# A change to a kernel

A Trainium2 kernel in raw Bass. Each change is traced through the code before it is run; then its result is given, and at the end why.

## The kernel

This version passes the check below. Parts that the changes do not touch are left out, as marked.

~~~python
from contextlib import ExitStack
import concourse.bass as bass
from concourse import mybir
ALU = mybir.AluOpType
ACT = mybir.ActivationFunctionType
F32 = mybir.dt.float32
BF16 = mybir.dt.bfloat16
I32 = mybir.dt.int32
AX = mybir.AxisListType.X
P = 128
CREDIT = 2
DEEP = 4
EPS = 1e-5
DROPPED = -1e30
def wait_all(eng, passed, *waits):
    for sem, value in waits:
        eng.wait_ge(sem, value)
    eng.sem_inc(passed, 1)
class Steps:
    def __init__(self, eng, sem, base, passed=None):
        self.eng, self.sem, self.base, self.n, self.passed = eng, sem, base, 0, passed
    def then(self, ins):
        ins.then_inc(self.sem, 1)
        self.n += 1
        if self.passed is not None:
            wait_all(self.eng, self.passed, (self.sem, self.base + self.n))
        else:
            self.eng.wait_ge(self.sem, self.base + self.n)
def spread(ap, shape):
    return ap.to_broadcast(shape)
class Net:
    def __init__(self, nc, ctx, t, B, S, D):
        self.nc, self.t, self.B, self.S, self.D = nc, t, B, S, D
        self.T = S // P
        self.H = ctx.enter_context(nc.sbuf_tensor("H", [P, B, self.T, D], F32))
        self.kept_h = nc.dram_tensor("kept_h", [P, B, self.T, D], F32)
        self.ident = ctx.enter_context(nc.sbuf_tensor("ident", [P, P], F32))
        self.used = []
    def semaphore(self, ctx, name):
        sem = ctx.enter_context(self.nc.semaphore(name))
        self.used.append(sem)
        return sem
    def clear_semaphores(self):
        numbers = [s.num for s in self.used]
        self.used = []
        with self.nc.Block() as block:
# ... lines 47 to 68 stand in the diff
        def sem(name):
            return net.semaphore(ctx, name)
        emb = sb("t_emb", [KW + 1, NK, P])
        w = sb("w", [KW + 1, NK, D])
        absw = sb("absw", [KW, NK, D])
        wsum = sb("wsum", [KW, 1])
        ones = sb("ones", [KW, KW])
        thr = sb("thr", [KW, 3])
# ... lines 77 to 144 stand in the diff
        def _(pool):
# ... lines 146 to 165 stand in the diff
            st = Steps(dve, weff_ready, 0)
            st.then(nc.vector.scalar_tensor_tensor(absw[:], w[0:KW], -1.0, w[0:KW], ALU.mult, ALU.max))
            nc.vector.reduce_sum(wsum[:], absw[:].rearrange("p k d -> p (k d)"), axis=AX).then_inc(wsum_ready, 1)
            dve.wait_ge(scale_ready, 1)
            nw = 1.0 / (96 * D)
            st.then(nc.vector.tensor_scalar(thr[:, 0:1], sum_ps[:], nw, None, ALU.mult))
            st.then(nc.vector.tensor_scalar(thr[:, 1:2], thr[:, 0:1], 1e-8, 0.5, ALU.add, ALU.mult))
            st.then(nc.vector.tensor_scalar(thr[:, 2:3], thr[:, 1:2], -1.0, None, ALU.mult))
            st.then(nc.vector.tensor_scalar(pos[:], w[0:KW], thr[:, 1:2], thr[:, 0:1], ALU.is_gt, ALU.mult))
            st.then(nc.vector.tensor_scalar(neg[:], w[0:KW], thr[:, 2:3], thr[:, 0:1], ALU.is_lt, ALU.mult))
# ... lines 176 to 256 stand in the diff
                "stage_u0": 26, "stage_u1": 29}
MAMBA_POOL = {"inverse_rms": 6}
MAMBA_TENSOR = {"output": 1, "project_ssm": 3, "project_dt": 5, "skip": 7, "transpose": 7, "project_u0": 9, "project_u1": 11,
                "project_gate": 13}
RING = 8
POOL_LAG = 5
LOAD = 2
SLOTS = 3
ON_POOL = (0, 4, 8, 12)
def states_in_order(NS):
    return [n for n in range(NS) if n not in ON_POOL] + list(ON_POOL)
def mamba_stage(net, X, layer):
    nc, t, B, S, D, T = net.nc, net.t, net.B, net.S, net.D, net.T
    NC, NS = t["m_A_log"].shape[2:4]
    R = t["m_dtproj_w"].shape[1]
    PART = 2 * NS
    DT0 = 3 * PART
    GROUPS = NS // LOAD
    NP = len(ON_POOL)
    NV = NS - NP
    BY_VECTOR = states_in_order(NS)[:NV]
    place = {n: j for j, n in enumerate(states_in_order(NS))}
    L = layer
    with ExitStack() as ctx:
        def sb(name, shape, dt=F32):
            return ctx.enter_context(nc.sbuf_tensor(f"m{L}_{name}", shape, dt))
        def sem(name):
            return net.semaphore(ctx, f"m{L}_{name}")
        def bank(name, *shape):
            return ctx.enter_context(nc.psum_tensor(f"m{L}_{name}", [P, *shape], F32))
        w_in = sb("w_in", [P, 2 * NC * P])
        w_conv = sb("w_conv", [P, 2, NC * P])
        w_norm = sb("w_norm", [P, 1])
        w_u = sb("w_u", [P, 2, NC * P])
        w_g = sb("w_g", [P, P])
        conv_b = sb("conv_b", [P, NC])
        w_x = sb("w_x", [P, NC, P])
# ... lines 294 to 301 left out
        half = sb("half", [P, T])
        sq = sb("sq", [P, T, D])
        ssq = sb("ssq", [P, T])
        rstd = sb("rstd", [P, T])
# ... lines 306 to 315 left out
        rest = sb("rest", [DT0, S])
# ... lines 317 to 322 left out
        c_rows = [nc.dram_tensor(f"m{L}_c_rows{k}", [NP, S], F32) for k in range(2)]
# ... lines 324 to 330 left out
        Y = bank("Y", NC, S)
        dA = bank("dA", SLOTS, S)
        loaded, pads, w_step, weights_ready = sem("loaded"), sem("pads"), sem("w_step"), sem("weights_ready")
        decay_ready = sem("decay_ready")
        sq_ready, ssq_ready, var_eps, rstd_ready = sem("sq_ready"), sem("ssq_ready"), sem("var_eps"), sem("rstd_ready")
# ... lines 336 to 347 left out
        yg_ready, out_ready, x_done = sem("yg_ready"), sem("out_ready"), sem("x_done")
        pool_passed, act_passed, sp_passed = sem("pool_passed"), sem("act_passed"), sem("sp_passed")
        block = ctx.enter_context(nc.Block())
        def rows(eng, first, body):
            first()
            body(0, 0, False, True, True)
            with eng.Fori(0, B // 2 - 2) as i:
# ... lines 355 to 361 left out
        @block.sync
        def _(sp):
            sp.dma_start(w_in[:], t["m_in_w"][L]).then_inc(loaded, 16)
            for pair in range(2):
                for copy in range(2):
                    sp.dma_start(w_conv[copy * D:(copy + 1) * D, pair, :],
                                 t["m_conv_w"][L, 3 - 2 * pair - copy].partition_broadcast(D)).then_inc(loaded, 16)
# ... lines 369 to 380 left out
            def load_c(r, k):
                wait_all(sp, sp_passed, (b_stored, r * 32 + 32))
                if not (isinstance(r, int) and r == 0):
                    wait_all(sp, sp_passed, (pool_hc_ready, r * NP))
                sp.dma_start(Cs[:], c_rows[k].ap().partition_broadcast(P)).then_inc(c_loaded, 16)
            def load_b(r, k, g):
                if isinstance(r, int) and r == 0 and g < 2:
# ... lines 388 to 391 left out
                rows_of_b = b_rows[k].ap()[g * LOAD:(g + 1) * LOAD].partition_broadcast(P)
                sp.dma_start(Bs[g % 2][:], rows_of_b).then_inc(b_loaded[g % 2], 16)
            def first():
# ... lines 395 to 402 left out
            rows(sp, first, body)
        @block.gpsimd
        def _(pool):
            nc.gpsimd.memset(half[:], -0.5).then_inc(pads, 1)
            nc.gpsimd.memset(xT[:], 0.0).then_inc(pads, 1)
            pool.wait_ge(pads, 2)
            pool.sem_inc(dbu_ready, RING)
            def inverse_rms(r):
                wait_all(pool, pool_passed, (ssq_ready, r + 1))
                nc.gpsimd.tensor_scalar(rstd[:], ssq[:], 1.0 / D, EPS, ALU.mult, ALU.add).then_inc(var_eps, 1)
                pool.wait_ge(var_eps, r + 1)
                nc.gpsimd.tensor_tensor(rstd[:], rstd[:], half[:], ALU.pow).then_inc(rstd_ready, 1)
            def exact_part(r):
                pool.wait_ge(lost_ready, r + 1)
                pool.wait_ge(dt_ps_read, r * 2 + 2)
                nc.gpsimd.tensor_tensor(pos[:], pos[:], ex[:], ALU.subtract).then_inc(exact_part_ready, 1)
            def step_sizes(r, k):
                pool.wait_ge(exact_part_ready, r + 1)
                pool.wait_ge(log_ready, r + 1)
                if not (isinstance(r, int) and r == 0):
                    pool.wait_ge(da_ready, (r * NS - NS) * NC)
                nc.gpsimd.tensor_tensor(dt[k][:], pos[:], one_ex[:], ALU.add).then_inc(dt_ready, 1)
# ... lines 425 to 429 left out
            def state_input(r, k, n):
# ... lines 431 to 435 left out
                nc.gpsimd.tensor_tensor(dBu[n % RING][:], dtu[:], Bs[g % 2][:, n % LOAD, :].unsqueeze(1).to_broadcast([P, NC, S]),
                                        ALU.mult).then_inc(dbu_ready, 1)
            def times_c(r, n):
# ... lines 439 to 442 left out
                if not (isinstance(r, int) and r == 0 and j < 2):
                    pool.wait_ge(pool_summed, r * NP + (j - 1))
                nc.gpsimd.tensor_tensor(hC_pool[j % 2][:], hs[n % RING][:], Cs[:, j, :].unsqueeze(1).to_broadcast([P, NC, S]),
                                        ALU.mult).then_inc(pool_hc_ready, 1)
            def first():
# ... lines 448 to 467 left out
            rows(pool, first, body)
        @block.scalar
        def _(act):
# ... lines 471 to 477 left out
            def row(r):
                return X[:, bass.ds(r, 1)].rearrange("p a t d -> p (a t) d")
            def squares(r):
                wait_all(act, act_passed, (ssq_ready, r))
                nc.scalar.activation(sq[:], row(r), ACT.Square).then_inc(sq_ready, 1)
            def normalise(r):
                wait_all(act, act_passed, (rstd_ready, r + 1), (xT_ps_ready, r))
                for m in range(T):
                    last = nc.scalar.activation(xn[:, m], row(r)[:, m].unsqueeze(1).to_broadcast([P, 2, D]), ACT.Identity,
                                                scale=rstd[:, m:m + 1])
                last.then_inc(xn_ready, 1)
# ... lines 489 to 493 left out
            def stage(r, pieces):
                act.wait_ge(silu_done, r)
                for j in pieces:
                    act.wait_ge(proj_ready, r * 4 + (j + 1))
                    bias = conv_b[:, j:j + 1] if j < NC else 0.0
                    nc.scalar.activation(raw[:, j, :], (W0, W1)[j % 2][:], ACT.Identity, bias=bias).then_inc(staged, 1)
            def activate(r, k):
                act.wait_ge(staged, r * 4 + 4)
                if not (isinstance(r, int) and r == 0):
                    act.wait_ge(yg_ready, r - 1)
                nc.scalar.activation(ug[k][:], raw[:], ACT.Silu).then_inc(silu_done, 1)
            def high_part(r, k):
                act.wait_ge(ssm_ready, r + 1)
                act.wait_ge(dt_ps_ready, r * 2)
                if not (isinstance(r, int) and r == 0):
# ... lines 509 to 512 left out
            def middle_part(r, k):
                m, lo = slice(PART, 2 * PART), slice(2 * PART, 3 * PART)
                act.wait_ge(rest_ready, r + 1)
                nc.scalar.copy(parts[k][m, :], rest[m, :]).then_inc(mid_ready, 1)
                act.wait_ge(lo_ready, r)
                nc.scalar.copy(mid[lo, :], rest[lo, :]).then_inc(mid_tmp, 1)
# ... lines 519 to 526 left out
            def softplus_exp(r):
                act.wait_ge(abs_ready, r * 2 + 2)
                nc.scalar.activation(ex[:], ex[:], ACT.Exp, scale=-1.0).then_inc(ex_ready, 1)
            def softplus_one(r):
                act.wait_ge(ex_ready, r + 1)
                act.wait_ge(dt_ready, r)
                nc.scalar.add(one_ex[:], ex[:], 1.0).then_inc(one_ex_ready, 1)
# ... lines 534 to 537 left out
            def decays(r, k, i):
# ... lines 539 to 543 left out
                nc.scalar.activation(dA[:, i % SLOTS, :], dt[k][:, c, :], ACT.Exp, scale=decay[:, c, n:n + 1]).then_inc(da_ready, 1)
            def first():
                for r in range(2):
                    squares(r)
                    normalise(r)
# ... lines 549 to 560 left out
            def body(r, k, back, more, norm):
                for i in range(NS * NC):
# ... lines 563 to 575 left out
                    if norm and i == MAMBA_SCALAR["normalise"]:
# ... lines 577 to 593 left out
        def _(dve):
# ... lines 595 to 608 left out
            dve.sem_inc(scan_done, SCANS)
            dve.sem_inc(hc_ready, NV)
            def row(r):
                return X[:, bass.ds(r, 1)].rearrange("p a t d -> p (a t) d")
            def sum_squares(r):
                dve.wait_ge(sq_ready, r + 1)
                if not (isinstance(r, int) and r == 0):
                    dve.wait_ge(rstd_ready, r)
                nc.vector.reduce_sum(ssq[:], sq[:], axis=AX).then_inc(ssq_ready, 1)
            def remainder(r, k):
# ... lines 619 to 621 left out
                nc.vector.tensor_tensor(rest[:], W1[0:DT0, :], parts[k][:], ALU.subtract).then_inc(rest_ready, 1)
            def low_part(r, k):
                lo = slice(2 * PART, 3 * PART)
                dve.wait_ge(mid_tmp, r + 1)
                nc.vector.tensor_tensor(parts[k][lo, :], rest[lo, :], mid[lo, :], ALU.subtract).then_inc(lo_ready, 1)
# ... lines 627 to 660 left out
            def first():
# ... lines 662 to 691 left out
        def _(pe):
# ... lines 693 to 695 left out
            def transpose(r):
                pe.wait_ge(xn_ready, r + 1)
                pe.wait_ge(dt_ps_read, r * NC)
                for m in range(T):
                    last = nc.tensor.transpose(W1[:, m * P:(m + 1) * P], xn[:, m].rearrange("p a d -> p (a d)"), net.ident[:])
                last.then_inc(xT_ps_ready, 1)
            def project_u(r, c):
# ... lines 703 to 705 left out
                for pair in range(2):
                    last = nc.tensor.matmul((W0, W1)[c][:], w_u[:, pair, c * P:(c + 1) * P],
# ... lines 708 to 714 left out
            def project_ssm(r, k):
                pe.wait_ge(silu_done, r + 1)
                pe.wait_ge(staged, r * 4 + 4)
                for c in range(NC):
                    last = nc.tensor.matmul(W1[:], w_x[:, c, :], u[k][:, c, :], start=(c == 0), stop=(c == NC - 1))
# ... lines 720 to 741 left out
            def sum_state(r, n):
# ... lines 743 to 745 left out
                for c in range(NC):
                    last = nc.tensor.matmul(Y[:, c, :], net.ident[:], hC[place[n] % 2][:, c, :], start=(n == BY_VECTOR[0]),
                                            stop=False)
                last.then_inc(summed, 1)
            def sum_pool_state(r, n, c):
                j = ON_POOL.index(n)
                pe.wait_ge(pool_hc_ready, r * NP + (j + 1))
                last = nc.tensor.matmul(Y[:, c, :], net.ident[:], hC_pool[j % 2][:, c, :], start=False, stop=(n == ON_POOL[-1]))
                if c == NC - 1:
                    last.then_inc(pool_summed, 1)
            def output(r, more):
# ... lines 757 to 762 left out
                for m in range(T):
                    for c in range(NC):
                        last = nc.tensor.matmul(W0[:, m * D:(m + 1) * D], yg[:, c, m * P:(m + 1) * P], w_out[:, c, :],
                                                start=(c == 0), stop=(c == NC - 1))
                last.then_inc(out_ready, 1)
            def first():
# ... lines 769 to 811 left out
def mamba_end_stage(net, X):
    nc, t, B, S, D, T = net.nc, net.t, net.B, net.S, net.D, net.T
    G = 4 if B % 4 == 0 else 2
    GROUPS = B // G
    SHAPE = [P, G * T, D]
    with ExitStack() as ctx:
        def sb(name, shape, dt=F32):
            return ctx.enter_context(nc.sbuf_tensor(f"e_{name}", shape, dt))
        def sem(name):
            return net.semaphore(ctx, f"e_{name}")
        affine = sb("affine", [P, 3, D])
        half = sb("half", [P, G * T])
        total_x, rstd_x = sb("total_x", [P, G * T]), sb("rstd_x", [P, G * T])
        total, rstd = sb("total", [P, G * T]), sb("rstd", [P, G * T])
        sq_x, sq = sb("sq_x", SHAPE), sb("sq", SHAPE)
        v, cen, w = sb("v", SHAPE), sb("cen", SHAPE), sb("w", SHAPE)
        kept = [sb(f"kept{k}", SHAPE) for k in range(2)]
        kept_loaded = [sem(f"kept_loaded{k}") for k in range(2)]
        loaded, set_up, dve_step, pool_step = sem("loaded"), sem("set_up"), sem("dve_step"), sem("pool_step")
        sq_x_ready, ssq_ready, rstd_x_ready = sem("sq_x_ready"), sem("ssq_ready"), sem("rstd_x_ready")
        cen_ready, sq_ready, var_ready, rstd_ready = sem("cen_ready"), sem("sq_ready"), sem("var_ready"), sem("rstd_ready")
        w_ready, added, pool_passed = sem("w_ready"), sem("added"), sem("pool_passed")
        sp_passed = sem("sp_passed")
        block = ctx.enter_context(nc.Block())
        def rows(tensor, i):
            return tensor[:, bass.ds(i * G, G)].rearrange("p b t d -> p (b t) d")
        def vec(k):
            return affine[:, k, :].unsqueeze(1).to_broadcast(SHAPE)
        @block.sync
        def _(sp):
            for k, name in enumerate(("normf_w", "post_g", "post_b")):
                sp.dma_start(affine[:, k, :], t[name].partition_broadcast(P)).then_inc(loaded, 16)
            def load_kept(i, k):
                src = net.kept_h.ap()[:, bass.ds(i * G, G)].rearrange("p b t d -> p (b t) d")
                sp.dma_start(kept[k][:], src).then_inc(kept_loaded[k], 16)
            for k in range(2):
                load_kept(k, k)
            with sp.Fori(0, GROUPS // 2 - 1) as i:
                for k in range(2):
                    wait_all(sp, sp_passed, (added, i * 2 + (k + 1)))
                    load_kept(i * 2 + (k + 2), k)
        @block.gpsimd
        def _(pool):
            nc.gpsimd.memset(half[:], -0.5).then_inc(set_up, 1)
            pool.wait_ge(set_up, 1)
            pool.wait_ge(loaded, 48)
            def inverse_root(st, src, dst, ready):
                st.then(nc.gpsimd.tensor_scalar(dst[:], src[:], 1.0 / D, EPS, ALU.mult, ALU.add))
                nc.gpsimd.tensor_tensor(dst[:], dst[:], half[:], ALU.pow).then_inc(ready, 1)
            def one_group(i, k, turn, more):
                st = Steps(pool, pool_step, i * POOL_STEPS + 1, pool_passed)
                if more:
                    wait_all(pool, pool_passed, (ssq_ready, i + 2))
                    inverse_root(st, total_x, rstd_x, rstd_x_ready)
                wait_all(pool, pool_passed, (var_ready, i + 1))
                inverse_root(st, total, rstd, rstd_ready)
                wait_all(pool, pool_passed, (w_ready, i + 1))
                st.then(nc.gpsimd.tensor_tensor(w[:], w[:], vec(1), ALU.mult))
                st.then(nc.gpsimd.tensor_tensor(w[:], w[:], vec(2), ALU.add))
                wait_all(pool, pool_passed, (kept_loaded[k], turn * 16 + 16))
                nc.gpsimd.tensor_tensor(rows(X, i), kept[k][:], w[:], ALU.add).then_inc(added, 1)
            POOL_STEPS = 4
            pool.wait_ge(ssq_ready, 1)
            inverse_root(Steps(pool, pool_step, 0), total_x, rstd_x, rstd_x_ready)
            with pool.Fori(0, GROUPS // 2 - 1) as i:
                for k in range(2):
                    one_group(i * 2 + k, k, i, True)
            one_group(GROUPS - 2, 0, GROUPS // 2 - 1, True)
            one_group(GROUPS - 1, 1, GROUPS // 2 - 1, False)
        @block.scalar
        def _(act):
            def square_x(i):
                nc.scalar.activation(sq_x[:], rows(X, i), ACT.Square).then_inc(sq_x_ready, 1)
            def square(i):
                act.wait_ge(cen_ready, i + 1)
                nc.scalar.activation(sq[:], cen[:], ACT.Square).then_inc(sq_ready, 1)
            square_x(0)
            with act.Fori(0, GROUPS - 1) as i:
                act.wait_ge(ssq_ready, i + 1)
                square_x(i + 1)
                square(i)
            square(GROUPS - 1)
        @block.vector
        def _(dve):
# ... lines 896 to 928 left out
def experts_stage(net, name, final_out):
    nc, t, B, S, D, T = net.nc, net.t, net.B, net.S, net.D, net.T
    E = t[f"{name}_gate"].shape[1]
# ... lines 932 to 935 left out
    RING = 4
    XC = 4
    EARLY = LEAD // PER
    PARTS = 3 * E
    F = D - 1
    final = final_out is not None
    with ExitStack() as ctx:
        def sb(n, shape, dt=F32):
            return ctx.enter_context(nc.sbuf_tensor(f"{name}_{n}", shape, dt))
        def sem(n):
            return net.semaphore(ctx, f"{name}_{n}")
        def bank(n, *shape):
            return ctx.enter_context(nc.psum_tensor(f"{name}_{n}", [P, *shape], F32))
# ... lines 949 to 955 left out
        affine = sb("affine", [P, 2, D])
# ... lines 957 to 959 left out
        both = sb("both", [P, D])
        half = sb("half", [P, T])
        total, rstd = sb("total", [P, T]), sb("rstd", [P, T])
        cen, sq = sb("cen", [P, T, D]), sb("sq", [P, T, D])
# ... lines 964 to 983 left out
        loaded, set_up, made = sem("loaded"), sem("set_up"), sem("made")
        ln_step, gate_step, out_step = sem("ln_step"), sem("gate_step"), sem("out_step")
        root_step, store_step = sem("root_step"), sem("store_step")
        var_ready, rstd_ready, xn_ready, x_kept_ready = sem("var_ready"), sem("rstd_ready"), sem("xn_ready"), sem("x_kept_ready")
# ... lines 988 to 991 left out
        h_ready, hid_ready, down_done = sem("h_ready"), sem("hid_ready"), sem("down_done")
# ... lines 993 to 995 left out
        pool_passed, pe_passed, dve_passed = sem("pool_passed"), sem("pe_passed"), sem("dve_passed")
        block = ctx.enter_context(nc.Block())
        LOADS = 12 + 2 * final
        full, small = [P, T, D], [P, T, E]
        SET_UP = 6
# ... lines 1001 to 1013 left out
        def _(sp):
            for h in range(2):
                sp.dma_start(w1[h * D:h * D + F], t[f"{name}_w1"][h * D:h * D + F]).then_inc(loaded, 16)
                sp.dma_start(w1[h * D + F:h * D + D], t[f"{name}_b1"][h:h + 1]).then_inc(loaded, 16)
                sp.dma_start(w1_last[h * D:h * D + F], t[f"{name}_w1"][h * D + F].partition_broadcast(F)).then_inc(loaded, 16)
            sp.dma_start(w2[:], t[f"{name}_w2"]).then_inc(loaded, 16)
            sp.dma_start(b2[:], t[f"{name}_b2"]).then_inc(loaded, 16)
            sp.dma_start(w_gate[0:F], t[f"{name}_gate"][0:F]).then_inc(loaded, 16)
            sp.dma_start(w_gate[F:D], t[f"{name}_gate_b"]).then_inc(loaded, 16)
            sp.dma_start(gate_last[0:F], t[f"{name}_gate"][F].partition_broadcast(F)).then_inc(loaded, 16)
            sp.dma_start(order[:], t[f"{name}_order"]).then_inc(loaded, 16)
            if final:
                sp.dma_start(affine[:, 0, :], t["f1_gamma"].partition_broadcast(P)).then_inc(loaded, 16)
                sp.dma_start(affine[:, 1, :], t["f1_beta"].partition_broadcast(P)).then_inc(loaded, 16)
                out = final_out.rearrange("b (t p) d -> b p t d", p=P)
                with sp.Fori(0, B // 2) as i:
                    for k in range(2):
                        sp.wait_ge(row_done, i * 2 + (k + 1))
                        sp.dma_start(out[i * 2 + k], result[k][:]).then_inc(stored[k], 16)
                for k in range(2):
                    sp.wait_ge(stored[k], 16 * (B // 2))
# ... lines 1035 to 1137 left out
        def _(dve):
# ... lines 1139 to 1154 left out
            LN_STEPS, GATE_STEPS, OUT_STEPS = 3, 20, 3
# ... lines 1156 to 1165 left out
            def normalise(r, k):
                dve.wait_ge(rstd_ready, r + 1)
                if not (isinstance(r, int) and r < 2):
                    dve.wait_ge(xT_ps_ready, r - 1)
                    if final:
                        dve.wait_ge(x_kept_ready, r - 1)
                shape = [P, T, 2, D]
                nc.vector.tensor_tensor(xn[k][:], cen[:].unsqueeze(2).to_broadcast(shape),
                                        rstd[:].unsqueeze(2).unsqueeze(3).to_broadcast(shape), ALU.mult).then_inc(xn_ready, 1)
# ... lines 1175 to 1383 left out
def attention_stage(net):
    nc, t, B, S, D, T = net.nc, net.t, net.B, net.S, net.D, net.T
    SCALE = float(D) ** -0.5
    RING = 4
    with ExitStack() as ctx:
        def sb(n, shape, dt=F32):
            return ctx.enter_context(nc.sbuf_tensor(f"a_{n}", shape, dt))
        def sem(n):
            return net.semaphore(ctx, f"a_{n}")
# ... lines 1393 to 1400 left out
        half = sb("half", [P, T])
        total, rstd = sb("total", [P, T]), sb("rstd", [P, T])
        cen, sq, xn = sb("cen", [P, T, D]), sb("sq", [P, T, D]), sb("xn", [P, T, D])
# ... lines 1404 to 1417 left out
        loaded, set_up, wvo_ps_ready, wvo_ready = sem("loaded"), sem("set_up"), sem("wvo_ps_ready"), sem("wvo_ready")
        ln_step, pool_step, end_step = sem("ln_step"), sem("pool_step"), sem("end_step")
        var_ready, rstd_ready, xn_ready = sem("var_ready"), sem("rstd_ready"), sem("xn_ready")
# ... lines 1421 to 1425 left out
        pool_passed, pe_passed = sem("pool_passed"), sem("pe_passed")
        block = ctx.enter_context(nc.Block())
        LOADS = 6
        SET_UP = 4
        LN_STEPS = 3
# ... lines 1431 to 1437 left out
        def _(sp):
            sp.dma_start(wq[:], t["a_wq"]).then_inc(loaded, 16)
            sp.dma_start(wk[:], t["a_wk"]).then_inc(loaded, 16)
            sp.dma_start(wv[:], t["a_wv"]).then_inc(loaded, 16)
            sp.dma_start(wo[:], t["a_wo"]).then_inc(loaded, 16)
            sp.dma_start(bo[:], t["a_bo"].partition_broadcast(P)).then_inc(loaded, 16)
            sp.dma_start(wvo[:, D:D + 2], t["a_first"]).then_inc(loaded, 16)
        @block.gpsimd
        def _(pool):
            nc.gpsimd.memset(half[:], -0.5).then_inc(set_up, 1)
            nc.gpsimd.memset(xT[:], 1.0).then_inc(set_up, 1)
            for k in range(2):
                nc.gpsimd.memset(v[k][:], 1.0).then_inc(set_up, 1)
            pool.wait_ge(set_up, SET_UP)
            with pool.Fori(0, B) as r:
                wait_all(pool, pool_passed, (var_ready, r + 1))
                st = Steps(pool, pool_step, r)
                st.then(nc.gpsimd.tensor_scalar(rstd[:], total[:], 1.0 / D, EPS, ALU.mult, ALU.add))
                nc.gpsimd.tensor_tensor(rstd[:], rstd[:], half[:], ALU.pow).then_inc(rstd_ready, 1)
# ... lines 1457 to 1511 left out
            def normalise(r):
                dve.wait_ge(rstd_ready, r + 1)
                if not (isinstance(r, int) and r == 0):
                    dve.wait_ge(xT_ps_ready, r)
                nc.vector.tensor_tensor(xn[:], cen[:], rstd[:].unsqueeze(2).to_broadcast(full), ALU.mult).then_inc(xn_ready, 1)
            def finish(r, k):
                st = Steps(dve, end_step, r * END_STEPS)
                ops = v_of(o_ps[k])
                dve.wait_ge(o_ready, r + 1)
                st.then(nc.vector.reciprocal(factor[:], ops[:, :, D]))
                st.then(nc.vector.tensor_tensor(factor[:], factor[:], mask[k][:, :, 0], ALU.mult))
                st.then(nc.vector.tensor_tensor(factor[:], factor[:], mask[k][:, :, 1], ALU.mult))
                nc.vector.tensor_tensor(o[:], ops[:, :, 0:D], factor[:].unsqueeze(2).to_broadcast(full), ALU.mult).then_inc(o_taken, 1)
                st.then(nc.vector.tensor_tensor(row_of_H(r), row_of_H(r), bo[:].unsqueeze(1).to_broadcast(full), ALU.add))
                dve.wait_ge(o_taken, r + 1)
                st.then(nc.vector.tensor_tensor(row_of_H(r), row_of_H(r), o[:], ALU.add))
# ... lines 1528 to 1630 left out
def tower(nc, t, out):
    B, S, D = out.shape
    with ExitStack() as ctx:
        net = Net(nc, ctx, t, B, S, D)
# ... lines 1635 to 1647 left out
def lay_out(i):
# ... lines 1649 to 1657 left out
    D = W.shape[0]
    tables = [("et", 0, 0, 0), ("fc", 0, 16, 64), ("sc", 1, 0, 0), ("of", 2, 0, 0), ("tt", 3, 0, 0), ("rc", 3, 16, 64)]
    E = np.zeros((33, 4, P), np.float32)
    Wt = np.zeros((32, 4, D), np.float32)
    ids = np.full((P, 4), -1, np.float32)
# ... lines 1663 to 1674 left out
    NL, _, E2 = inw.shape
# ... lines 1676 to 1679 left out
    R, NS = a["L0_attn_dtproj_w"].shape[2], a["L0_attn_A_log"].shape[2]
# ... lines 1681 to 1683 left out
    rows = c(c_rows, c_rows, c_rows, xp[:, :R], bc[:, :NS], axis=1).transpose(0, 2, 1)
# ... lines 1685 to 1689 left out
    def experts(name, w1, b1, w2, b2, gate, gate_b):
        E, H, D = w1.shape
# ... lines 1692 to 1710 left out
def kernel(**inputs):
# ... lines 1712 to 1717 left out
    B, S = inputs["x"].shape
    D = inputs["L0_tok_W"].shape[0]
# ... lines 1720 to 1722 left out
~~~

## The check

Each version is built for the chip and then run in the instruction-level simulator with its race detector on. The run must end, and the outputs must be finite and agree with the reference within bounds. A version can fail by a data race, a semaphore race, a deadlock, NaN or inf, wrong values, a read of memory that it has not written, or a refusal by the build. The simulator fills memory that was never written with NaN and refuses most reads of bytes that still belong to an earlier tile. The race detector takes semaphore waits and drains, with what follows from them, as order. Queue order serves between TensorE's matmuls and transposes, except in the row-tile case below; on another engine it does not order a compute instruction's write after an earlier compute instruction's read, whatever the distance. It also counts as data races, when nothing orders them, two engines on one PSUM bank and 32-partition quadrant, reads included; two matmuls from different row tiles of one tiling mode into one bank and quadrant; and two Pool instructions in which different Q7 cores both read or both write the same 16 partitions, the cores being counted from each operand's start partition. A wait on an engine's compute instruction covers its earlier compute instructions. Most reads of SBUF or PSUM bytes last written under another tensor's name are refused, padding included.

## Change 1, to the kernel above

~~~diff
--- before.py
+++ after.py
@@ -47,22 +47,17 @@
             @block.gpsimd
             def _(pool):
                 pool.sem_clear(range(min(numbers), max(numbers) + 1))
-def centre_and_variance(nc, st, x, total, centred, square, shape):
-    D = shape[-1]
-    st.then(nc.vector.reduce_sum(total, x, axis=AX))
-    st.then(nc.vector.scalar_tensor_tensor(centred, total.unsqueeze(2).to_broadcast(shape), -1.0 / D, x,
-                                           ALU.mult, ALU.add))
-    st.then(nc.vector.tensor_tensor(square, centred, centred, ALU.mult))
-    return nc.vector.reduce_sum(total, square, axis=AX)
 def token_stage(net, X):
     nc, t, B, S, D, T = net.nc, net.t, net.B, net.S, net.D, net.T
     PAIRS = B // 2
     N = 2 * S
     NT = 2 * T
     NK = 4
+    IDS_RING = 4
+    Z_RING = 3
     KW = t["tok_W"].shape[0]
     SHAPE = [P, NT, D]
-    LN_STEPS = 3
+    H_STEPS = 3
     with ExitStack() as ctx:
         def sb(name, shape, dt=F32):
             return ctx.enter_context(nc.sbuf_tensor(name, shape, dt))
@@ -77,68 +72,76 @@
         pos = sb("pos", [KW, NK, D])
         neg = sb("neg", [KW, NK, D])
         weff = sb("weff", [KW + 1, NK, D])
+        tab_sum = sb("tab_sum", [P, NK])
+        centred = sb("centred", [P, NK, D])
         table = sb("table", [P, NK, 3, D], BF16)
         rest = sb("rest", [P, NK, D])
         vocab = sb("vocab", [P, NK])
         affine = sb("affine", [P, 4, D])
         half = sb("half", [P, NT])
-        ids = [sb(f"ids{k}", [P, NK, N], I32) for k in range(2)]
+        ids = [sb(f"ids{k}", [P, NK, N], I32) for k in range(IDS_RING)]
         hot = [sb(f"hot{k}", [P, NK, N], BF16) for k in range(2)]
-        total = sb("total", [P, NT])
-        rstd = sb("rstd", [P, NT])
-        cen = sb("cen", SHAPE)
-        sq = sb("sq", SHAPE)
+        sq_z = [sb(f"sq_z{k}", SHAPE) for k in range(2)]
+        total_z, rstd_z = [sb(f"total_z{k}", [P, NT]) for k in range(2)], [sb(f"rstd_z{k}", [P, NT]) for k in range(2)]
+        zn = [sb(f"zn{k}", SHAPE) for k in range(2)]
         h = [sb(f"h{k}", SHAPE) for k in range(2)]
-        z = [ctx.enter_context(nc.psum_tensor(f"z{k}", SHAPE, F32)) for k in range(2)]
+        mean = sb("mean", [P, NT])
+        cen = [sb(f"cen{k}", SHAPE) for k in range(2)]
+        sq_h = [sb(f"sq_h{k}", SHAPE) for k in range(2)]
+        total_h, rstd_h = [sb(f"total_h{k}", [P, NT]) for k in range(2)], [sb(f"rstd_h{k}", [P, NT]) for k in range(2)]
+        xs = [sb(f"xs{k}", SHAPE) for k in range(2)]
+        z = [ctx.enter_context(nc.psum_tensor(f"z{k}", SHAPE, F32)) for k in range(Z_RING)]
         tab_ps = ctx.enter_context(nc.psum_tensor("tab_ps", [P, NK, D], F32))
         sum_ps = ctx.enter_context(nc.psum_tensor("sum_ps", [KW, 1], F32))
-        loaded = sem("loaded")
-        set_up = sem("set_up")
-        wsum_ready = sem("wsum_ready")
-        scale_ready = sem("scale_ready")
-        weff_ready = sem("weff_ready")
-        tables_ready = sem("tables_ready")
-        table_split = sem("table_split")
-        ids_loaded = [sem(f"ids_loaded{k}") for k in range(2)]
-        hot_ready = sem("hot_ready")
-        z_ready = sem("z_ready")
-        dve_step = sem("dve_step")
-        var_ready = sem("var_ready")
-        pool_step = sem("pool_step")
-        pool_passed, dve_passed = sem("pool_passed"), sem("dve_passed")
-        rstd_ready = sem("rstd_ready")
+        loaded, set_up = sem("loaded"), sem("set_up")
+        wsum_ready, scale_ready, weff_ready = sem("wsum_ready"), sem("scale_ready"), sem("weff_ready")
+        tables_ready, table_split = sem("tables_ready"), sem("table_split")
+        ids_loaded = [sem(f"ids_loaded{k}") for k in range(IDS_RING)]
+        hot_ready, z_ready = sem("hot_ready"), sem("z_ready")
+        sq_z_ready, total_z_ready, rstd_z_ready, zn_ready = sem("sq_z_ready"), sem("total_z_ready"), sem("rstd_z_ready"), sem("zn_ready")
+        h_step, h_ready, cen_ready = sem("h_step"), sem("h_ready"), sem("cen_ready")
+        h_kept = [sem(f"h_kept{k}") for k in range(2)]
+        sq_h_ready, total_h_ready, rstd_h_ready, xs_ready = sem("sq_h_ready"), sem("total_h_ready"), sem("rstd_h_ready"), sem("xs_ready")
+        root_z_step, root_h_step = sem("root_z_step"), sem("root_h_step")
         x_scaled, x_done = sem("x_scaled"), sem("x_done")
-        h_ready, h_kept = sem("h_ready"), [sem(f"h_kept{k}") for k in range(2)]
         block = ctx.enter_context(nc.Block())
         IDS = [("id_event", 0, 0, 64), ("id_fault", 0, 64, 64), ("id_syscall", 1, 0, P), ("id_opcode", 2, 0, P),
-               ("id_transition", 3, 0, 64), ("id_result", 3, 64, 64)]
+               ("id_transition", 3, 0, 64), ("id_result", 3, 64, 4)]
+        SET_UP = 2 + IDS_RING
+        def pair_of(tensor, p):
+            return tensor[:, 2 * p:2 * p + 2].rearrange("p b t d -> p (b t) d")
+        def vec(k):
+            return affine[:, k, :].unsqueeze(1).to_broadcast(SHAPE)
         @block.sync
         def _(sp):
-            sp.dma_start(net.ident[:], t["ident"]).then_inc(loaded, 16)
+            sp.dma_start(w[0:KW], t["tok_W"]).then_inc(loaded, 16)
             sp.dma_start(emb[:], t["tok_E"]).then_inc(loaded, 16)
-            sp.dma_start(w[0:KW], t["tok_W"]).then_inc(loaded, 16)
             sp.dma_start(weff[KW:KW + 1], t["tok_b"]).then_inc(loaded, 16)
             sp.dma_start(vocab[:], t["vocab"]).then_inc(loaded, 16)
+            def load_ids(p):
+                k = p % IDS_RING
+                for name, tile, first, rows in IDS:
+                    src = t[name].rearrange("(q two) s -> q (two s)", two=2)[p].partition_broadcast(rows)
+                    if rows < 64 and p == 0:
+                        sp.wait_ge(set_up, SET_UP)
+                    sp.dma_start(ids[k][first:first + rows, tile, :], src).then_inc(ids_loaded[k], 16)
+            def keep_h(p):
+                sp.wait_ge(h_ready, p + 1)
+                dst = net.kept_h.ap()[:, 2 * p:2 * p + 2].rearrange("p b t d -> p (b t) d")
+                sp.dma_start(dst, h[p % 2][:]).then_inc(h_kept[p % 2], 16)
+            for p in range(2):
+                load_ids(p)
             for k, name in enumerate(("tok_gamma", "tok_beta", "pre_g", "pre_b")):
                 sp.dma_start(affine[:, k, :], t[name].partition_broadcast(P)).then_inc(loaded, 16)
-            def load_ids(p, k):
-                for name, tile, first, rows in IDS:
-                    src = t[name].rearrange("(q two) s -> q (two s)", two=2)[p].partition_broadcast(rows)
-                    sp.dma_start(ids[k][first:first + rows, tile, :], src).then_inc(ids_loaded[k], 16)
-            def keep_h(p, k):
-                sp.wait_ge(h_ready, p + 1)
-                dst = net.kept_h.ap()[:, bass.ds(p * 2, 2)].rearrange("p b t d -> p (b t) d")
-                sp.dma_start(dst, h[k][:]).then_inc(h_kept[k], 16)
-            load_ids(0, 0)
-            load_ids(1, 1) if PAIRS > 1 else None
-            if PAIRS > 2:
-                with sp.Fori(0, PAIRS // 2 - 1) as i:
-                    for k in range(2):
-                        sp.wait_ge(hot_ready, i * 2 + (k + 1))
-                        load_ids(i * 2 + (k + 2), k)
-                        keep_h(i * 2 + k, k)
-            for k in range(2):
-                keep_h(PAIRS - 2 + k, k)
+            sp.dma_start(net.ident[:], t["ident"]).then_inc(loaded, 16)
+            for p in range(2, IDS_RING):
+                load_ids(p)
+            for i in range(-2, PAIRS + 1):
+                if i + 2 + IDS_RING < PAIRS:
+                    sp.wait_ge(hot_ready, i + 3)
+                    load_ids(i + 2 + IDS_RING)
+                if i >= 1:
+                    keep_h(i - 1)
             for k in range(2):
                 sp.wait_ge(h_kept[k], 16 * (PAIRS // 2))
         @block.gpsimd
@@ -146,20 +149,77 @@
             nc.gpsimd.memset(ones[:], 1.0).then_inc(set_up, 1)
             nc.gpsimd.memset(half[:], -0.5).then_inc(set_up, 1)
             pool.wait_ge(set_up, 2)
+            for k in range(IDS_RING):
+                nc.gpsimd.memset(ids[k][64:P, NK - 1, :], 0).then_inc(set_up, 1)
+            pool.wait_ge(set_up, SET_UP)
             pool.wait_ge(loaded, 16 * 9)
-            def one_pair(p):
-                for n in range(3):
-                    st = Steps(pool, pool_step, p * 3 + n)
-                    wait_all(pool, pool_passed, (var_ready, p * 3 + (n + 1)))
-                    st.then(nc.gpsimd.tensor_scalar(rstd[:], total[:], 1.0 / D, EPS, ALU.mult, ALU.add))
-                    nc.gpsimd.tensor_tensor(rstd[:], rstd[:], half[:], ALU.pow).then_inc(rstd_ready, 1)
-                wait_all(pool, pool_passed, (x_scaled, p + 1))
-                x = X[:, bass.ds(p * 2, 2)].rearrange("p b t d -> p (b t) d")
-                nc.gpsimd.tensor_tensor(x, x, affine[:, 2, :].unsqueeze(1).to_broadcast(SHAPE), ALU.mult).then_inc(x_done, 1)
-                wait_all(pool, pool_passed, (x_done, p * 2 + 1))
-                nc.gpsimd.tensor_tensor(x, x, affine[:, 3, :].unsqueeze(1).to_broadcast(SHAPE), ALU.add).then_inc(x_done, 1)
-            with pool.Fori(0, PAIRS) as p:
-                one_pair(p)
+            def root_z(p):
+                k = p % 2
+                pool.wait_ge(total_z_ready, p + 1)
+                if p >= 2:
+                    pool.wait_ge(zn_ready, p - 1)
+                nc.gpsimd.tensor_scalar(rstd_z[k][:], total_z[k][:], 1.0 / D, EPS, ALU.mult, ALU.add).then_inc(root_z_step, 1)
+                pool.wait_ge(root_z_step, p + 1)
+                nc.gpsimd.tensor_tensor(rstd_z[k][:], rstd_z[k][:], half[:], ALU.pow).then_inc(rstd_z_ready, 1)
+            def root_h(p):
+                k = p % 2
+                pool.wait_ge(total_h_ready, p + 1)
+                if p >= 2:
+                    pool.wait_ge(xs_ready, p - 1)
+                nc.gpsimd.tensor_scalar(rstd_h[k][:], total_h[k][:], (1.0 + EPS) / D, EPS * EPS, ALU.mult, ALU.add).then_inc(root_h_step, 1)
+                pool.wait_ge(root_h_step, p + 1)
+                nc.gpsimd.tensor_tensor(rstd_h[k][:], rstd_h[k][:], half[:], ALU.pow).then_inc(rstd_h_ready, 1)
+            def finish(p):
+                x = pair_of(X, p)
+                pool.wait_ge(xs_ready, p + 1)
+                nc.gpsimd.tensor_tensor(x, xs[p % 2][:], vec(2), ALU.mult).then_inc(x_scaled, 1)
+                pool.wait_ge(x_scaled, p + 1)
+                nc.gpsimd.tensor_tensor(x, x, vec(3), ALU.add).then_inc(x_done, 1)
+            for i in range(PAIRS + 2):
+                if i >= 2:
+                    root_h(i - 2)
+                if i < PAIRS:
+                    root_z(i)
+                if i >= 2:
+                    finish(i - 2)
+        @block.scalar
+        def _(act):
+            def square_z(p):
+                act.wait_ge(z_ready, p + 1)
+                if p >= 2:
+                    act.wait_ge(total_z_ready, p - 1)
+                nc.scalar.activation(sq_z[p % 2][:], z[p % Z_RING][:], ACT.Square).then_inc(sq_z_ready, 1)
+            def normalise_z(p):
+                k = p % 2
+                act.wait_ge(rstd_z_ready, p + 1)
+                if p >= 2:
+                    act.wait_ge(h_ready, p - 1)
+                for m in range(NT):
+                    last = nc.scalar.activation(zn[k][:, m, :], z[p % Z_RING][:, m, :], ACT.Identity, scale=rstd_z[k][:, m:m + 1])
+                last.then_inc(zn_ready, 1)
+            def square_h(p):
+                act.wait_ge(cen_ready, p + 1)
+                if p >= 2:
+                    act.wait_ge(total_h_ready, p - 1)
+                nc.scalar.activation(sq_h[p % 2][:], cen[p % 2][:], ACT.Square).then_inc(sq_h_ready, 1)
+            def normalise_h(p):
+                k = p % 2
+                act.wait_ge(rstd_h_ready, p + 1)
+                if p >= 2:
+                    act.wait_ge(x_scaled, p - 1)
+                for m in range(NT):
+                    last = nc.scalar.activation(xs[k][:, m, :], cen[k][:, m, :], ACT.Identity, scale=rstd_h[k][:, m:m + 1])
+                last.then_inc(xs_ready, 1)
+            square_z(0)
+            for i in range(PAIRS + 2):
+                if 1 <= i <= PAIRS:
+                    normalise_z(i - 1)
+                if i >= 2:
+                    normalise_h(i - 2)
+                if 1 <= i <= PAIRS:
+                    square_h(i - 1)
+                if i + 1 < PAIRS:
+                    square_z(i + 1)
         @block.vector
         def _(dve):
             dve.wait_ge(loaded, 16 * 9)
@@ -176,81 +236,83 @@
             st.then(nc.vector.tensor_tensor(pos[:], pos[:], neg[:], ALU.subtract))
             st.then(nc.vector.tensor_tensor(pos[:], pos[:], w[0:KW], ALU.subtract))
             st.then(nc.vector.tensor_tensor(weff[0:KW], w[0:KW], pos[:], ALU.add))
-            dve.wait_ge(tables_ready, 1)
-            st = Steps(dve, table_split, 0)
-            st.then(nc.vector.tensor_copy(table[:, :, 0, :], tab_ps[:]))
-            st.then(nc.vector.tensor_tensor(rest[:], tab_ps[:], table[:, :, 0, :], ALU.subtract))
-            st.then(nc.vector.tensor_copy(table[:, :, 1, :], rest[:]))
-            st.then(nc.vector.tensor_tensor(table[:, :, 2, :], rest[:], table[:, :, 1, :], ALU.subtract))
-            def one_hot(p, k, turn, tiles=range(NK)):
-                dve.wait_ge(ids_loaded[k], turn * (16 * len(IDS)) + 16 * len(IDS))
-                if not (isinstance(p, int) and p < 2):
-                    dve.wait_ge(z_ready, p - 1)
+            def one_hot(p, tiles):
+                if tiles[0] == 0:
+                    dve.wait_ge(ids_loaded[p % IDS_RING], (p // IDS_RING + 1) * (16 * len(IDS)))
+                    if p >= 2:
+                        dve.wait_ge(z_ready, p - 1)
                 for tile in tiles:
-                    last = nc.vector.tensor_scalar(hot[k][:, tile, :], ids[k][:, tile, :], vocab[:, tile:tile + 1],
+                    last = nc.vector.tensor_scalar(hot[p % 2][:, tile, :], ids[p % IDS_RING][:, tile, :], vocab[:, tile:tile + 1],
                                                    None, ALU.is_equal)
                 if tiles[-1] == NK - 1:
                     last.then_inc(hot_ready, 1)
-            def normalise(p, k, turn, following=None):
-                xr = X[:, bass.ds(p * 2, 2)].rearrange("p b t d -> p (b t) d")
-                hr = h[k][:]
-                st = Steps(dve, dve_step, p * STEPS, passed=dve_passed)
-                dve.wait_ge(z_ready, p + 1)
-                for n, (src, dst) in enumerate(((z[k][:], hr), (hr, xr), (xr, xr))):
-                    centre_and_variance(nc, st, src, total[:], cen[:], sq[:], SHAPE).then_inc(var_ready, 1)
-                    if following is not None and n < 2:
-                        one_hot(*following, range(n * NK // 2, (n + 1) * NK // 2))
-                    dve.wait_ge(rstd_ready, p * 3 + (n + 1))
-                    if n == 0 and not (isinstance(turn, int) and turn == 0):
-                        dve.wait_ge(h_kept[k], turn * 16)
-                    st.then(nc.vector.tensor_tensor(dst, cen[:], rstd[:].unsqueeze(2).to_broadcast(SHAPE), ALU.mult))
-                    if n == 2:
-                        dve.sem_inc(x_scaled, 1)
-                    if n == 0:
-                        g, b = affine[:, n, :], affine[:, n + 1, :]
-                        st.then(nc.vector.tensor_tensor(dst, dst, g.unsqueeze(1).to_broadcast(SHAPE), ALU.mult))
-                        st.then(nc.vector.tensor_tensor(dst, dst, b.unsqueeze(1).to_broadcast(SHAPE), ALU.add))
-                        dve.sem_inc(h_ready, 1)
-                assert st.n == STEPS
-            STEPS = 3 * 4 + 2
-            one_hot(0, 0, 0)
-            if PAIRS > 1:
-                one_hot(1, 1, 0)
-            normalise(0, 0, 0)
-            normalise(1, 1, 0, (2, 0, 1))
-            normalise(2, 0, 1, (3, 1, 1))
-            with dve.Fori(1, PAIRS // 2 - 1) as i:
-                normalise(i * 2 + 1, 1, i, (i * 2 + 2, 0, i + 1))
-                normalise(i * 2 + 2, 0, i + 1, (i * 2 + 3, 1, i + 1))
-            normalise(PAIRS - 1, 1, PAIRS // 2 - 1)
+            one_hot(0, range(NK))
+            dve.wait_ge(tables_ready, 1)
+            st = Steps(dve, table_split, 0)
+            st.then(nc.vector.reduce_sum(tab_sum[:], tab_ps[:], axis=AX))
+            st.then(nc.vector.scalar_tensor_tensor(centred[:], tab_sum[:].unsqueeze(2).to_broadcast([P, NK, D]), -1.0 / D, tab_ps[:],
+                                                   ALU.mult, ALU.add))
+            st.then(nc.vector.tensor_copy(table[:, :, 0, :], centred[:]))
+            st.then(nc.vector.tensor_tensor(rest[:], centred[:], table[:, :, 0, :], ALU.subtract))
+            st.then(nc.vector.tensor_copy(table[:, :, 1, :], rest[:]))
+            st.then(nc.vector.tensor_tensor(table[:, :, 2, :], rest[:], table[:, :, 1, :], ALU.subtract))
+            one_hot(1, range(NK))
+            def sum_z(p):
+                dve.wait_ge(sq_z_ready, p + 1)
+                if p >= 2:
+                    dve.wait_ge(root_z_step, p - 1)
+                nc.vector.reduce_sum(total_z[p % 2][:], sq_z[p % 2][:], axis=AX).then_inc(total_z_ready, 1)
+            def affine_h(p):
+                k = p % 2
+                st = Steps(dve, h_step, p * H_STEPS)
+                dve.wait_ge(zn_ready, p + 1)
+                if p >= 2:
+                    dve.wait_ge(h_kept[k], (p // 2) * 16)
+                st.then(nc.vector.tensor_tensor(h[k][:], zn[k][:], vec(0), ALU.mult))
+                st.then(nc.vector.tensor_tensor(h[k][:], h[k][:], vec(1), ALU.add))
+                dve.sem_inc(h_ready, 1)
+                st.then(nc.vector.reduce_sum(mean[:], h[k][:], axis=AX))
+                if p >= 2:
+                    dve.wait_ge(xs_ready, p - 1)
+                nc.vector.scalar_tensor_tensor(cen[k][:], mean[:].unsqueeze(2).to_broadcast(SHAPE), -1.0 / D, h[k][:],
+                                               ALU.mult, ALU.add).then_inc(cen_ready, 1)
+            def sum_h(p):
+                dve.wait_ge(sq_h_ready, p + 1)
+                if p >= 2:
+                    dve.wait_ge(root_h_step, p - 1)
+                nc.vector.reduce_sum(total_h[p % 2][:], sq_h[p % 2][:], axis=AX).then_inc(total_h_ready, 1)
+            for i in range(PAIRS + 1):
+                if i < PAIRS:
+                    sum_z(i)
+                if i + 2 < PAIRS:
+                    one_hot(i + 2, range(NK // 2))
+                if i >= 1:
+                    affine_h(i - 1)
+                if i + 2 < PAIRS:
+                    one_hot(i + 2, range(NK // 2, NK))
+                if i >= 1:
+                    sum_h(i - 1)
         @block.tensor
         def _(pe):
-            pe.wait_ge(set_up, 2)
+            pe.wait_ge(set_up, SET_UP)
             pe.wait_ge(wsum_ready, 1)
             nc.tensor.matmul(sum_ps[:], ones[:], wsum[:], start=True, stop=True).then_inc(scale_ready, 1)
             pe.wait_ge(weff_ready, 9)
             for tile in range(NK):
                 last = nc.tensor.matmul(tab_ps[:, tile, :], emb[:, tile, :], weff[:, tile, :], start=True, stop=True)
             last.then_inc(tables_ready, 1)
-            pe.wait_ge(table_split, 4)
-            def project(p, k):
+            pe.wait_ge(table_split, 6)
+            for p in range(PAIRS):
                 pe.wait_ge(hot_ready, p + 1)
-                if not (isinstance(p, int) and p < 2):
-                    pe.wait_ge(rstd_ready, p * 3 - 5)
+                if p >= Z_RING:
+                    pe.wait_ge(zn_ready, p - Z_RING + 1)
                 for m in range(NT):
                     for tile in range(NK):
                         for part in range(3):
-                            last = nc.tensor.matmul(z[k][:, m, :], hot[k][:, tile, m * P:(m + 1) * P],
+                            last = nc.tensor.matmul(z[p % Z_RING][:, m, :], hot[p % 2][:, tile, m * P:(m + 1) * P],
                                                     table[:, tile, part, :], start=(tile == 0 and part == 0),
                                                     stop=(tile == NK - 1 and part == 2))
                 last.then_inc(z_ready, 1)
-            project(0, 0)
-            if PAIRS > 1:
-                project(1, 1)
-            if PAIRS > 2:
-                with pe.Fori(0, PAIRS // 2 - 1) as i:
-                    for k in range(2):
-                        project(i * 2 + (k + 2), k)
 MAMBA_VECTOR = {"sum_squares": 1, "gate_output": 2, "residual": 5, "remainder": 6, "low_part": 8, "rounding_loss": 10}
 MAMBA_SCALAR = {"squares": 1, "stage_gate": 1, "activate": 8, "high_part": 13, "normalise": 14, "middle_part": 15,
                 "softplus0": 17, "softplus1": 18, "softplus_exp": 19, "softplus_one": 21, "copy_xT": 22, "softplus_log": 24,
~~~

### Trace

1. The hunks in order.
   - The module-level `centre_and_variance` is deleted. `IDS_RING = 4`, `Z_RING = 3` and `H_STEPS = 3` arrive.
   - Allocation: `tab_sum` and `centred`; four `ids`; pairs of `sq_z`, `total_z`, `rstd_z`, `zn`, `cen`, `sq_h`, `total_h`, `rstd_h`, `xs`; one `mean`; three `z` banks. The semaphore set is new. `id_result` now fills 4 rows.
   - SP: new load order, a wait on `set_up`, unrolled `load_ids` and `keep_h`.
   - Pool: memsets of `ids[k][64:P, NK - 1]`, then `root_z`, `root_h`, `finish`.
   - ACT: a new program of squares and scalings.
   - DVE: centred table, six split steps, `sum_z`, `affine_h`, `sum_h`.
   - PE: unrolled loop over `z[p % Z_RING]`.

2. Does anything still call the deleted helper? No printed line does. The layer-norm code of the experts and attention stages is left out, so a call there can be neither shown nor excluded; this stays a residual risk.

3. Space. `w_conv[copy * D:(copy + 1) * D]` over 128 partitions suggests D = 64. If S = 512, then NT = 8 and one `z` is 8·64·4 = 2048 B, exactly one bank. Three `z`, `tab_ps` and `sum_ps` need at most five of the eight banks. `ids` is 4·16 KiB = 64 KiB, `hot` 16 KiB, the twelve SHAPE buffers 24 KiB, and weights and tables about 13 KiB: roughly 117 KiB beside H and X. B is not printed, so the total cannot be closed. The mamba stage holds eight-deep rings beside the same H and X, so a large B is unlikely.

4. Start-up. Pool raises `set_up` to 2, waits, issues four memsets and waits for 6, all before its wait on `loaded`. SP's `load_ids(0)` waits for 6 only at `id_result`, so no cycle forms. Rows 64:68 are overwritten by DMA after the memset. Rows 68:128 reach DVE ordered, because `ids_loaded` ≥ 96 includes a DMA issued after that wait. For p = 1..3 the same earlier SP wait holds. Core numbering: a memset starting at partition 64 maps cores differently from `half` at partition 0, but `pool.wait_ge(set_up, 2)` and `pool.wait_ge(set_up, SET_UP)` fence both sides.

5. Do four rows suffice for `id_result`? Rows above hold 0, which matches no vocab entry if those entries are the `-1` of `np.full((P, 4), -1)`. The size of the result table is not printed. A size of at most 4 gives right values.

6. `loaded` counts w, emb, bias, vocab, four affine rows and ident: 9·16 = 144, as waited. Ids ring: p = 4 is loaded at i = -2 after `hot_ready` ≥ 1, which covers the reads of pair 0. In general p = i + 6 waits for i + 3 = p - 3, covering pair p - 4. `ids_loaded` waits are 96, then 192; second-turn DMAs cannot start before the first 96 are consumed.

7. Table. `weff_ready` still counts 9. DVE runs six `st.then` steps, and PE waits for 6. `centred` has one PSUM input, `tab_ps`, and one from SBUF, so the one-PSUM-input limit for VectorE in the Trainium skill's PSUM page holds. Each one-hot sum of centred rows, bias included, is the centred z, so `total_z / D` is the variance.

8. Double norm. With variance v, the old path gave c/sqrt(v+e), then divided by sqrt(v/(v+e)+e). The product is c/sqrt(v(1+e)+e²), and `(1.0 + EPS) / D, EPS * EPS` matches. `h` is still kept after the first affine.

9. PSUM. PE writes `z[p % 3]` after `zn_ready` ≥ p - 2, so `normalise_z(p-3)` has finished, and `square_z(p-3)` before it on ACT. At p = 3 the wait is 1. ACT is the only reader of z. `tab_ps` is read by DVE while PE sits at `table_split`. Do z banks share? The passing version had DVE reading z0 beside PE writing z1, unordered, so they lie apart.

10. Reuse on DVE. `hot[p % 2]` waits for `z_ready` ≥ p - 1. `h[k]` waits for `h_kept` ≥ 16·(p//2); its read by `cen` of p-2 is covered through `cen_ready`, `square_h` and `sum_h`'s wait. Is `mean` unguarded? `reduce_sum(mean)` of p follows the `cen` read of p-1. Queue order would not serve, but between them `sum_h(p-1)` waits `sq_h_ready` ≥ p, raised by ACT after `cen_ready` ≥ p. Ordered. `cen[k]` waits `xs_ready` ≥ p - 1. `total_z` and `total_h` wait the matching root steps.

11. Reuse on ACT and Pool. `sq_z` waits `total_z_ready` ≥ p-1; `zn` waits `h_ready` ≥ p-1, raised after the multiply that reads it. `sq_h` waits `total_h_ready`; `xs` waits `x_scaled` ≥ p-1. `rstd_z` and `rstd_h` wait `zn_ready` and `xs_ready`. The in-place add in `finish` waits `x_scaled` ≥ p+1.

12. Deadlock, by hand. Trip 0: ACT does `square_z(0)` and `square_z(1)`; DVE does `sum_z(0)`, then `one_hot(2)` on `z_ready` ≥ 1; Pool does `root_z(0)`. Trip 1: ACT `normalise_z(0)`, DVE `sum_z(1)` and `affine_h(0)`, ACT `square_h(0)`, DVE `sum_h(0)`. Trip 2: Pool `root_h(0)`, `root_z(2)`, `finish(0)`; ACT `normalise_z(1)`, `normalise_h(0)`, `square_h(1)`, `square_z(3)`. Pool's `root_z(2)` needs `sum_z(2)`, fed by ACT trip 1. Each ACT trip i asks for totals from DVE trip i-1 and `cen` from trip i, and that `cen` needs only the `normalise_z(i-1)` which opens the trip.

13. SP in that schedule: `affine_h(p)` needs `keep_h(p-2)`, issued at i = p-1 after `hot_ready` ≥ p+2. `one_hot(p+1)` ends in DVE trip p-1, earlier than `affine_h(p)` in trip p+1. At the end, i = PAIRS and PAIRS+1 drain `normalise_z`, `normalise_h` and `finish`, and `keep_h(PAIRS-1)` runs at i = PAIRS. No cycle appears.

14. Weighing. No printed line gives a fault. The riskiest new access is the single `mean`, closed by `dve.wait_ge(sq_h_ready, p + 1)`. What remains rests on what is not printed: another caller of the deleted helper, the size of the result vocabulary, and the SBUF total. The forecast is a pass.

Verdict before the run: it passes the check (chance of passing: 82 in 100).

### Result

The version passed the check. It also gave the right result on a Trainium2 chip.

## Why change 1 passed

A near version failed with a data race:

~~~text
RaceCondition: Serialization hazard (Pool instruction with Q7 core 0 writing SBUF partitions 64-79 then Pool instruction with Q7 core 4 writing SBUF partitions 64-79): the earlier instruction is Pool instruction #9 and engine Pool is only synchronized with Pool instructions through #4 when the current instruction issues; two Q7 cores both reading, or both writing, the same 16 SBUF partitions at the same time can corrupt data and hang the Pool engine (seen on trn2 hardware). Make the Pool engine wait for the earlier instruction's completion before it issues the current one.
Earlier instruction:
[cut]
~~~

From that version to this one:

~~~diff
--- before.py
+++ after.py
@@ -48,11 +48,4 @@
             def _(pool):
                 pool.sem_clear(range(min(numbers), max(numbers) + 1))
-def centre_and_variance(nc, st, x, total, centred, square, shape):
-    D = shape[-1]
-    st.then(nc.vector.reduce_sum(total, x, axis=AX))
-    st.then(nc.vector.scalar_tensor_tensor(centred, total.unsqueeze(2).to_broadcast(shape), -1.0 / D, x,
-                                           ALU.mult, ALU.add))
-    st.then(nc.vector.tensor_tensor(square, centred, centred, ALU.mult))
-    return nc.vector.reduce_sum(total, square, axis=AX)
 def token_stage(net, X):
     nc, t, B, S, D, T = net.nc, net.t, net.B, net.S, net.D, net.T
@@ -155,7 +148,8 @@
         def _(pool):
             nc.gpsimd.memset(ones[:], 1.0).then_inc(set_up, 1)
+            nc.gpsimd.memset(half[:], -0.5).then_inc(set_up, 1)
+            pool.wait_ge(set_up, 2)
             for k in range(IDS_RING):
                 nc.gpsimd.memset(ids[k][64:P, NK - 1, :], 0).then_inc(set_up, 1)
-            nc.gpsimd.memset(half[:], -0.5).then_inc(set_up, 1)
             pool.wait_ge(set_up, SET_UP)
             pool.wait_ge(loaded, 16 * 9)
~~~

The easiest place to break is the start of the Pool program. `nc.gpsimd.memset(half[:], -0.5)` starts at partition 0, so core 4 writes partitions 64-79. `nc.gpsimd.memset(ids[k][64:P, NK - 1, :], 0)` starts at partition 64, so core 0 writes 64-79. The buffers differ, but two Q7 cores meet on the same 16 partitions. The check's statement and the message both count that as a race; the message adds that it can corrupt data and hang the engine on trn2.

Here `half` is written first and `pool.wait_ge(set_up, 2)` stands before the four `ids` memsets. `pool.wait_ge(set_up, SET_UP)`, with SET_UP = 2 + 4 = 6, stands before later Pool work. The near version issued the `ids` memsets first, then `half`, with no wait between. That matches "Q7 core 0 writing SBUF partitions 64-79 then ... Q7 core 4"; the pair is likely an `ids` memset and the `half` memset, since the message's listing is cut.

The rest holds by waits as well. The single `mean` is guarded because `sum_h(p-1)` waits `sq_h_ready` ≥ p before `reduce_sum` of pair p. `z[p % Z_RING]` is rewritten only after `zn_ready` ≥ p - 2.

The trace in hindsight. The forecast was right. Step 4 decided it: it named the different core numbering and both Pool fences, though step 14 ranked `mean` as the riskier access. Step 12 is false where it says "that `cen` needs only the `normalise_z(i-1)`". `affine_h(i-1)` also waits `h_kept` and `xs_ready` ≥ i - 2, and sits behind `sum_z(i)` and the first half of `one_hot(i + 2)`. Those come from earlier ACT and Pool trips, PE and SP, so no cycle follows. Steps 2, 3 and 5 rested on what is not printed: other callers of the helper, the sizes, and the result vocabulary. The result settles that the build needs no deleted name, that space suffices, and that four result rows serve the tested inputs.

To carry over. When a Pool memset that starts at partition 64 is added beside Pool instructions that start at partition 0, recount which Q7 core writes each group of 16 partitions and find a completion wait between them, even when the buffers differ.
